# A change to a kernel

A Trainium2 kernel in raw Bass. Each change is traced through the code before it is run; then its result is given, and at the end why.

## The inputs

The reference program's inputs, by name, type and shape:

~~~text
L0_attn_x: float32 [4, 1024, 256]
L0_attn_w_qkv: float32 [768, 256]
L0_attn_w_proj: float32 [256, 256]
L0_attn_b_proj: float32 [256]
L0_attn_q_gamma: float32 [16]
L0_attn_q_beta: float32 [16]
L0_attn_k_gamma: float32 [16]
L0_attn_k_beta: float32 [16]
L0_ffn_w_gate: int32 [768, 256]
L0_ffn_w_up: int32 [768, 256]
L0_ffn_w_down: int32 [256, 768]
L1_attn_w_qkv: float32 [256, 768]
L1_attn_w_out: float32 [256, 256]
L1_attn_head_scales: float32 [8]
L1_ffn_norm_weight: float32 [256]
L1_ffn_router_weight: float32 [16, 256]
L1_ffn_router_bias: float32 [16]
L1_ffn_fc1_weight: float32 [12, 1024, 256]
L1_ffn_fc1_bias: float32 [12, 1024]
L1_ffn_fc2_weight: float32 [12, 256, 1024]
L1_ffn_fc2_bias: float32 [12, 256]
L1_ffn_constant_vectors: float32 [2, 256]
~~~

## The kernel

This version passes the check below. Parts that the changes do not touch are left out, as marked.

~~~python
from contextlib import ExitStack
import numpy as np
import concourse.bass as bass
from concourse import mybir
F32 = mybir.dt.float32
BF16 = mybir.dt.bfloat16
I32 = mybir.dt.int32
U32 = mybir.dt.uint32
ALU = mybir.AluOpType
ACT = mybir.ActivationFunctionType
AX = mybir.AxisListType
P = 128
BATCH, SEQ, DIM = 4, 1024, 256
TOKENS = BATCH * SEQ
TILES = TOKENS // P
TPB = SEQ // P
CD = DIM // P
BLK = 512
TPK = BLK // P
BLOCKS = TOKENS // BLK
PARTS = 3
MASKED = -1.0e30
LN_EPS = 1e-5
E, CAP = 16, 512
SLOT_COLS = 256 + 4
# ... lines 26 to 31 left out
QK_BLK = QK_COLS // P
# ... lines 33 to 40 left out
C_COLS = C_SPARE + TPK
# ... lines 42 to 53 left out
    for at, table in ((C_COS, cos), (C_SIN, sin)):
# ... lines 55 to 63 left out
class Alloc:
    def __init__(self, nc, ctx, phase):
        self.nc, self.ctx, self.phase = nc, ctx, phase
        self.sems = []
        ctx.callback(self.clear)
    def sb(self, name, shape, dt=F32):
        return self.ctx.enter_context(self.nc.sbuf_tensor(f"{self.phase}_{name}", shape, dt))
    def ps(self, name, shape, dt=F32):
        return self.ctx.enter_context(self.nc.psum_tensor(f"{self.phase}_{name}", shape, dt))
    def sem(self, name):
        self.sems.append(self.nc.alloc_semaphore(f"{self.phase}_{name}"))
        return self.sems[-1]
    def clear(self):
        self.nc.clear_and_free_semaphores(self.sems)
        self.nc.all_engine_barrier()
class Overlay:
    def __init__(self, nc, phase):
        self.nc, self.phase, self.end = nc, phase, nc.sbuf_usable_end // 32 * 32
    def sb(self, name, shape, dt=F32):
        self.end -= -(-int(np.prod(shape[1:])) * mybir.dt.size(dt) // 32) * 32
        return self.nc.alloc_sbuf_tensor_at(f"{self.phase}_{name}", shape, dt, offset=self.end)
def phase_qkv0(nc, d, keep, stacks):
    with ExitStack() as ctx:
# ... lines 87 to 96 left out
        eps = a.sb("eps", [P, 1])
# ... lines 98 to 100 left out
        std = a.sb("std", [P, 2, 2 * H0])
        rstd = a.sb("rstd", [P, 2, 2 * H0])
# ... lines 103 to 109 left out
        warm = a.sb("warm", [P, 1])
# ... lines 111 to 116 left out
        eps_set, vaug_zero, vaug_set, neg_set = a.sem("eps_set"), a.sem("vaug_zero"), a.sem("vaug_set"), a.sem("neg_set")
# ... lines 118 to 120 left out
        prep = a.sem("prep")
        qk_ready, v_ready, v_free = a.sem("qk_ready"), a.sem("v_ready"), a.sem("v_free")
        sq_done, red_done, std_done, rstd_done = (a.sem(n) for n in ("sq_done", "red_done", "std_done", "rstd_done"))
        z_done, za_done, zb_done, zs_done, y_done = (a.sem(n) for n in ("z_done", "za_done", "zb_done", "zs_done", "y_done"))
# ... lines 125 to 247 left out
        def _(act):
# ... lines 249 to 255 left out
            def steps(b, lo, hi):
                for k in range(lo, hi):
# ... lines 258 to 273 left out
                    if k < TPB:
                        act.wait_ge(red_done, n + 1)
                        act.activation(std[:, k % 2], ss[:, k % 2], ACT.Sqrt, bias=eps[:, 0:1],
                                       scale=1.0 / D0).then_inc(std_done, 1)
# ... lines 278 to 365 left out
class Shared:
# ... lines 367 to 370 left out
        def sb(name, kb, shape, dt=F32):
            return nc.alloc_sbuf_tensor_at("x_" + name, shape, dt, offset=top + kb * 1024)
# ... lines 373 to 375 left out
        self.sums = sb("sums", 0, [P, 2, CD, BLK])
# ... lines 377 to 384 left out
        self.sums_in = [a.sem(f"sums_in{i}") for i in range(2)]
# ... lines 386 to 395 left out
    def load_sums(self, sp, d, n):
        tok, i = slice(n * BLK, (n + 1) * BLK), n % 2
        sums = d["att0"].rearrange("g (j r) n -> (g j) r n", r=VS0)
# ... lines 399 to 412 left out
class Stacks0:
# ... lines 414 to 419 left out
    def add(self, a, buffers):
# ... lines 421 to 426 left out
    def load(self, sp, d, b, hg, what="qkv"):
        tok = bass.ds(b * SEQ, SEQ)
        for name, stack, side, first_blk in (("q", self.q, 0, 0), ("k", self.k, 1, QK_BLK // 2)):
            if name not in what:
                continue
            for s, pair in enumerate(PAIRS1):
                rows = d["halves0"][pair[side] * QK_BLK + first_blk + hg // 2, (hg % 2) * 64:(hg % 2) * 64 + 64, tok]
# ... lines 434 to 439 left out
def phase_attention0(nc, d, keep, weights, stacks, shared):
    HALVES = SEQ // BLK
    ROUNDS = HALVES * TPB
    UNITS = ROUNDS * G0
# ... lines 444 to 490 left out
        return sum(due(v) for v in range(-UNITS, UNITS)) - UNITS
    def values_after(k):
        v, end, found = quarters_through(k - 1), quarters_through(k), []
# ... lines 494 to 498 left out
    def copied_after(half):
        end = UNITS // HALVES if half == 0 else 0
# ... lines 501 to 505 left out
    with ExitStack() as ctx:
# ... lines 507 to 541 left out
        def _(sp):
            def rows(u):
# ... lines 544 to 899 left out
def phase_ffn0(nc, d, keep, weights, shared):
    with ExitStack() as ctx:
# ... lines 902 to 906 left out
        eps, warm = a.sb("eps", [P, 1]), a.sb("warm", [P, 1])
        sums, shares, xin, sums_in, xin_in = shared.sums, shared.shares, shared.xin, shared.sums_in, shared.xin_in
# ... lines 909 to 921 left out
        stats = a.sb("stats", [P, 2, TPK, 6])
        moments = a.sb("moments", [P, 2, TPK, 2])
        std = a.sb("std", [P, 2, TPK])
        rstd = a.sb("rstd", [P, 2, TPK])
        halves = a.sb("halves", [P, HALVES1, 4, BLK])
        vaug = a.sb("vaug", [P, 2, HG1, TPK, G1, VS1])
        TR = [a.ps(f"TR{i}", [P, BLK]) for i in range(2)]
# ... lines 929 to 932 left out
        prep, vset = a.sem("prep"), a.sem("vset")
# ... lines 934 to 1157 left out
        def _(dve):
# ... lines 1159 to 1172 left out
            def norm(which, src, out, n, done, x_done):
                dve.wait_ge(S["std" + done], n + 1)
                dve.reciprocal(rstd[:, which], std[:, which]).then_inc(S["rstd" + done], 1)
                dve.wait_ge(S["rstd" + done], n + 1)
                for t in range(TPK):
                    dve.tensor_scalar(out[:, t], src[:, t], moments[:, which, t, 0:1], rstd[:, which, t:t + 1],
                                      ALU.subtract, ALU.mult).then_inc(S[x_done], 1)
# ... lines 1180 to 1192 left out
            def step(b, h):
# ... lines 1194 to 1230 left out
                for t in range(TPK):
                    if t == TPK // 2 and (other := lagged(b, h, 0)):
                        low_halves(other[0], x1T, [bank[:] for bank in PG], "x1")
                    if now:
                        n, i, new = now
                        dve.wait_ge(S["downed"], n * TPK + t + 1)
                        dve.tensor_tensor(s2[:, t], x1[:, i, t], PO[t % 2][:, 0:DIM], ALU.add).then_inc(S["summed2"], 1)
# ... lines 1238 to 1247 left out
def load_keys1(sp, d, g, q, k, arrived):
    hg, tok = g % HG1, slice(g // HG1 * SEQ, (g // HG1 + 1) * SEQ)
    for stack, side, first_blk in ((q, 0, 0), (k, 1, 2)):
        for s, pair in enumerate(PAIRS1):
            rows = d["qk1"][pair[side] * 4 + first_blk + hg // 2, (hg % 2) * 64:(hg % 2) * 64 + 64, tok]
            sp.dma_start(stack[s * D1:(s + 1) * D1].bitcast(F32), rows.rearrange("(j p) n -> p j n", p=D1)).then_inc(arrived, 16)
# ... lines 1254 to 1258 left out
E_COPY, E_CONST, E_MLP = 1, 2, 4
MLPS = E - E_MLP
TOP_K = 2
SLOTS = E * CAP
SUM_ROWS = TOKENS + CAP
NOWHERE = float(2 * SLOTS)
class Routed:
    def __init__(self, nc, ctx):
        a = Alloc(nc, ctx, "r")
        self.x3 = a.sb("x3", [P, TILES, DIM])
        self.x3_out, self.last_x3_out = a.sem("x3_out"), a.sem("last_x3_out")
        self.sums_in = [a.sem(f"sums_in{n}") for n in range(BLOCKS)]
    def store(self, eng, d, n, out):
        eng.dma_start(d["sums1"][n * BLK:(n + 1) * BLK, :].rearrange("(t p) c -> p t c", p=P),
                      self.x3[:, n * TPK:(n + 1) * TPK]).then_inc(out, 16)
    def load_sums(self, sp, d, n):
        sp.dma_start(self.x3[:, n * TPK:(n + 1) * TPK].rearrange("p t c -> p (t c)"),
                     d["sums1"][n * BLK:(n + 1) * BLK, :].rearrange("(p t) c -> p (t c)", p=P)).then_inc(self.sums_in[n], 16)
class Routing:
    UNITS = [(0, TPB), (TPB, TPB), (2 * TPB, TPB), (3 * TPB, TPK), (3 * TPB + TPK, TPK)]
# ... lines 1279 to 1302 left out
    def __init__(self, nc, ctx, const, weights, tokens, PM, max_taken, entry):
        a = Alloc(nc, ctx, "e")
        self.tokens, self.PM, self.max_taken, self.entry = tokens, PM, max_taken, entry
        self.iota = const[:, C_IOTA:C_IOTA + E]
        self.sums = [weights.w1[:, p].rearrange("p i (c n) -> p i c n", n=BLK) for p in range(2)]
# ... lines 1308 to 1317 left out
        self.before = a.sb("before", [P, P], BF16)
        self.ones = a.sb("ones", [P, P], BF16)
        self.eps = a.sb("eps", [P, 1])
        self.xn = a.sb("xn", [P, TPB, SLOT_COLS])
        self.stats = a.sb("stats", [P, TPB, 6])
        self.moments = a.sb("moments", [P, TPB, 2])
        self.vareps, self.rvar, self.meansq, self.shift = (a.sb(n, [P, TPB]) for n in ("vareps", "rvar", "meansq", "shift"))
# ... lines 1325 to 1338 left out
        self.sums_in = [a.sem(f"sums_in{i}") for i in range(HPS)]
# ... lines 1340 to 1344 left out
        self.w_in, self.prep, self.seen, self.pool_seen = (a.sem(n) for n in ("w_in", "prep", "seen", "pool_seen"))
        self.var_step = [a.sem(f"var_step{i}") for i in range(2)]
        self.step = [a.sem(f"step{i}") for i in range(2)]
        (self.weighed, self.projected, self.stat, self.aggr, self.rooted, self.unrooted, self.shifted, self.x3_done,
         self.x3_turned, self.logits_ready, self.expd_done, self.counted, self.ranks_ready, self.routed,
         self.xn_done, self.scattered) = (
            a.sem(n) for n in ("weighed", "projected", "stat", "aggr", "rooted", "unrooted", "shifted", "x3_done",
# ... lines 1352 to 1384 left out
        return sum(len(cls.parts(i)) for i in range(u + 1))
# ... lines 1386 to 1401 left out
    def free(self, eng, *name):
        n = self.entry[name]
        eng.wait_ge(self.max_taken[n % 2], n // 2 + 1)
    def taken(self, eng, *name):
        n = self.entry[name]
        eng.wait_ge(self.max_taken[n % 2], n // 2 + 2)
# ... lines 1408 to 1416 left out
    def send_sums(self, sp, outT, g, half):
# ... lines 1418 to 1420 left out
        for j in range(G1):
            rows = slice(j * P // G1, (j + 1) * P // G1)
            sp.dma_start(self.totals[rows, half], outT[j * VS1 + D1:j * VS1 + D1 + 1, half]).then_inc(self.totals_in[half], 16)
        if b > 1:
            sp.wait_ge(self.projected, (b - 1) * HPS)
        for j in range(G1):
            to = (hg * G1 + j) * D1
            sp.dma_start(self.sums[b % 2][to % P:to % P + D1, half, to // P], outT[j * VS1:j * VS1 + D1, half])\
              .then_inc(self.sums_in[half], 16)
# ... lines 1430 to 1435 left out
    def load_shares(self, sp, d, g, half):
# ... lines 1437 to 1442 left out
        to = hg * G1 * D1
        sp.dma_start(self.shares[b % 2][to % P:to % P + G1 * D1, half, to // P], share).then_inc(self.shares_in[half], 16)
# ... lines 1445 to 1458 left out
    def multiply(self, pe, ident, spare, u, k):
# ... lines 1460 to 1462 left out
        if n is not None:
            self.fill(pe, ident, spare, "project", n)
            out = self.bank("project", n)
            if n == 0:
                pe.wait_ge(self.prep, self.PREP)
# ... lines 1468 to 1508 left out
    def activate(self, act, u, k):
# ... lines 1510 to 1512 left out
        if k == self.ROOTS:
            if u == 0:
                act.wait_ge(self.prep, self.PREP)
            act.wait_ge(self.var_step[u % 2], u // 2 * 3 + 3)
            act.activation(self.roots[:, 0, us], self.moments[:, us, 1], ACT.Sqrt, bias=self.eps[:, 0:1])
            act.activation(self.roots[:, 1, us], self.meansq[:, us], ACT.Sqrt, bias=self.eps[:, 0:1]).then_inc(self.rooted, 1)
        for tile in self.tiles_at(u, k, self.NORM):
            t = tile % TPB
            act.wait_ge(self.shifted, u + 1)
            act.activation(self.tokens.x3[:, tile], self.x2[:, t // TPK, t % TPK], ACT.Identity,
                           bias=self.shift[:, t:t + 1], scale=self.rroots[:, 0, t:t + 1]).then_inc(self.x3_done, 1)
# ... lines 1524 to 1531 left out
    def invert_totals(self, dve, g, half):
        dve.wait_ge(self.totals_in[half], self.TOTAL_DMAS * (g + 1))
        dve.reciprocal(self.totals[:, half], self.totals[:, half]).then_inc(self.totals_made[half], 1)
    def choose(self, dve, u, k):
# ... lines 1536 to 1539 left out
        def tiles(row):
            return row.unsqueeze(2).to_broadcast([P, count, E])
        def past(n):
            dve.wait_ge(step, u // 2 * self.STEPS + n)
        for c in range(CD):
            n = self.block_at(u, k - c, self.WEIGH_LAST if u == len(self.UNITS) - 1 else self.WEIGH)
            if n is not None:
                i = n % HPS
                if c == 0:
                    dve.wait_ge(self.sums_in[i], self.SUM_DMAS * HG1 * (b + 1))
                    dve.wait_ge(self.shares_in[i], 16 * HG1 * (b + 1))
                sums = self.sums[b % 2][:, i, c]
                dve.tensor_tensor(sums, sums, self.shares[b % 2][:, i, c], ALU.mult).then_inc(self.weighed, 1)
        for i, first in enumerate(self.STATS[:len(self.blocks(u))]):
            if first <= k < first + 2:
# ... lines 1555 to 1557 left out
                for t in (2 * (k - first), 2 * (k - first) + 1):
                    dve.bn_stats(self.stats[:, n % HPS * TPK + t], self.x2[:, n % HPS, t]).then_inc(self.stat, 1)
# ... lines 1560 to 1567 left out
        if n is not None:
            dve.wait_ge(self.stat, (n + 1) * TPK)
            dve.sem_inc(self.seen, 1)
            for t in range(n % HPS * TPK, (n % HPS + 1) * TPK):
                dve.bn_aggr(self.moments[:, t], self.stats[:, t]).then_inc(self.aggr, 1)
        if k == self.VARIANCE:
            dve.wait_ge(self.aggr, start + count)
            dve.tensor_scalar(self.vareps[:, us], self.moments[:, us, 1], LN_EPS, None, ALU.add).then_inc(var_step, 1)
            dve.wait_ge(var_step, u // 2 * 3 + 1)
            dve.reciprocal(self.rvar[:, us], self.vareps[:, us]).then_inc(var_step, 1)
        if k == self.VARIANCE + 1:
            dve.wait_ge(var_step, u // 2 * 3 + 2)
            dve.tensor_tensor(self.meansq[:, us], self.moments[:, us, 1], self.rvar[:, us], ALU.mult).then_inc(var_step, 1)
        if k == self.DEVIATION:
            if u == 0:
                dve.wait_ge(self.prep, self.PREP)
            dve.wait_ge(self.rooted, u + 1)
            dve.reciprocal(self.rroots[:, :, us], self.roots[:, :, us]).then_inc(self.unrooted, 1)
            dve.wait_ge(self.unrooted, u + 1)
            dve.scalar_tensor_tensor(out=self.shift[:, us], in0=self.moments[:, us, 0], scalar=-1.0, in1=self.rroots[:, 0, us],
                                     op0=ALU.mult, op1=ALU.mult).then_inc(self.shifted, 1)
# ... lines 1589 to 1614 left out
        if k == self.CHOICE + 2:
            past(2)
            dve.tensor_tensor(self.below[:, us], self.logits[:, us], tiles(self.top[:, us]), ALU.subtract).then_inc(step, 1)
        if k == self.EXPS + 1:
            dve.wait_ge(self.expd_done, u + 1)
            dve.tensor_reduce(self.total[:, us], self.expd[:, us], AX.X, ALU.add).then_inc(step, 1)
            past(4)
            dve.reciprocal(self.rtotal[:, us], self.total[:, us]).then_inc(step, 1)
            past(5)
            dve.tensor_tensor(self.prob[:, us], self.expd[:, us], tiles(self.rtotal[:, us]), ALU.mult).then_inc(step, 1)
            past(6)
            dve.sem_inc(self.seen, 1)
        for tile in self.tiles_at(u, k, self.CHOICE + 5):
            t = tile % TPB
            best = dve.max(self.best[:, t], self.prob[:, t])
            if tile == start + count - 1:
                best.then_inc(step, 1)
                past(7)
                dve.sem_inc(self.seen, 1)
# ... lines 1634 to 1653 left out
        if k == self.CHOICE + 11:
            for i in range(3):
                past(11 + i)
                ahead = lead - (1 << i)
                dve.tensor_tensor(self.scan[i + 1][:, lead:lead + count], self.scan[i][:, lead:lead + count],
                                  self.scan[i][:, ahead:ahead + count], ALU.add).then_inc(step, 1)
# ... lines 1660 to 1668 left out
        if k == self.RANKS + 1:
            self.taken(dve, "ranks", u)
            dve.tensor_reduce(self.rank[:, us], self.ranked[:, us], AX.X, ALU.add).then_inc(step, 1)
# ... lines 1672 to 1674 left out
        if k == self.RANKS + 2:
# ... lines 1676 to 1679 left out
            dve.tensor_tensor(self.weight[:, us], self.best[:, us, 0:TOP_K], self.kept[:, us], ALU.mult).then_inc(step, 1)
# ... lines 1681 to 1683 left out
            dve.tensor_tensor(self.wsum[:, us], self.weight[:, us, 0], self.weight[:, us, 1], ALU.add).then_inc(step, 1)
            past(18)
            dve.tensor_tensor(self.to_slot[:, us], self.target[:, us], self.slot[:, us], ALU.add)
            dve.scalar_tensor_tensor(out=self.divisor[:, us], in0=self.wsum[:, us], scalar=0.0, in1=self.wsum[:, us],
                                     op0=ALU.is_le, op1=ALU.add).then_inc(step, 1)
        if k == self.RANKS + 3:
            past(19)
            dve.reciprocal(self.rwsum[:, us], self.divisor[:, us]).then_inc(step, 1)
            past(20)
            dve.tensor_tensor(self.xn[:, us, DIM + 2:DIM + 2 + TOP_K], self.weight[:, us],
                              self.rwsum[:, us].unsqueeze(2).to_broadcast([P, count, TOP_K]), ALU.mult).then_inc(self.routed, 1)
    def prepare(self, pool, const):
# ... lines 1696 to 1700 left out
        last.then_inc(self.prep, 1)
        pool.tensor_copy(self.xn[:, :, DIM], const[:, C_NAMES:C_NAMES + TPB]).then_inc(self.prep, 1)
        pool.tensor_copy(self.before[:], const[:, C_BEFORE:C_BEFORE + P]).then_inc(self.prep, 1)
        pool.wait_ge(self.w_in, self.W_DMAS)
        pool.tensor_tensor(self.wrn[:], self.wr[:], self.nwc[:].to_broadcast([P, CD, E]), ALU.mult).then_inc(self.prep, 1)
    def send(self, pool, d, u, k):
        start, count = self.UNITS[u]
        if self.SCATTER <= k < self.SCATTER + count * TOP_K:
            t, c = (start + (k - self.SCATTER) // TOP_K) % TPB, (k - self.SCATTER) % TOP_K
            if k == self.SCATTER:
                pool.wait_ge(self.routed, u + 1)
                pool.wait_ge(self.xn_done, start + count)
                pool.sem_inc(self.pool_seen, 1)
            pool.indirect_dma_start(out=d["slots"], out_offset=bass.IndirectOffsetOnAxis(
                ap=self.to_slot[:, t, c:c + 1].bitcast(U32), axis=0), in_=self.xn[:, t], in_offset=None,
                bounds_check=SLOTS - 1, oob_is_err=False).then_inc(self.scattered, 16)
FFN = 1024
FC = FFN // P
class ExpertWeights:
# ... lines 1720 to 1724 left out
        self.b2 = a.sb("b2", [P, 2, DIM])
        self.w1_in = [a.sem(f"w1_in{i}") for i in range(2)]
        self.w2_in = [a.sem(f"w2_in{i}") for i in range(2)]
    def load_up(self, eng, d, one, i):
        eng.dma_start(self.w1[:, i], d["L1_ffn_fc1T"][one].rearrange("o (c p) f -> p (o c) f", p=P))\
           .then_inc(self.w1_in[i], 16)
        eng.dma_start(self.b1[:, i], d["L1_ffn_fc1_biasT"][one].rearrange("o p c -> p (o c)")).then_inc(self.w1_in[i], 16)
    def load_down(self, eng, d, one, i):
        eng.dma_start(self.w2[:, i], d["L1_ffn_fc2T"][one].rearrange("o (c p) n -> p (o c) n", p=P))\
           .then_inc(self.w2_in[i], 16)
        eng.dma_start(self.b2[:, i], d["L1_ffn_fc2_bias"][one].to_broadcast([P, DIM])).then_inc(self.w2_in[i], 16)
def experts(nc, ctx, d, keep, weights, tokens, banks):
    ST = CAP // P
    PLAIN = E_MLP - E_COPY
    TR, PH, PY = banks
    WARM = (50, 8)
    a, over = Alloc(nc, ctx, "f"), Overlay(nc, "f")
    ident = keep["const"][:, C_IDENT:C_IDENT + P]
    w1, w2, b1, b2 = weights.w1, weights.w2, weights.b1, weights.b2
    w2_high, w2_low = (over.sb(f"w2_{half}", [P, 2, FC, DIM], F32R) for half in ("high", "low"))
    y = over.sb("y", [P, 2, ST, DIM])
    plain = over.sb("plain", [P, PLAIN, ST, SLOT_COLS])
    constant = over.sb("constant", [P, E_MLP - E_CONST, DIM])
    plain_share = over.sb("plain_share", [P, PLAIN, 2, ST])
    plain_far, plain_coef = (over.sb("plain_" + n, [P, PLAIN, ST]) for n in ("far", "coef"))
    plain_to = over.sb("plain_to", [P, PLAIN, ST], I32)
    share, far = over.sb("share", [P, 2, ST]), over.sb("far", [P, ST])
    coef = over.sb("coef", [P, 2, ST])
    to = over.sb("to", [P, 2, ST], I32)
    warm = over.sb("warm", [P, 1])
    h = over.sb("h", [P, 4, CAP])
    h_high, h_low = (over.sb(f"h_{half}", [P, FC, CAP], F32R) for half in ("high", "low"))
# ... lines 1757 to 1766 stand in the diff
    def over_experts(eng, body, after_first=None):
        for i in range(2):
# ... lines 1769 to 1779 stand in the diff
            e = n if isinstance(s, int) else sp.snap(n)
            at = bass.ds(e * CAP + E_MLP * CAP if isinstance(s, int) else sp.snap(n * CAP + E_MLP * CAP), CAP)
            one = bass.ds(e, 1)
            if not first(s):
                sp.wait_ge(turned, (n - 1) * CD)
                sp.wait_ge(to_ready, n - 1)
            sp.dma_start(x[:, i], d["slots"][at, :].rearrange("(t p) c -> p t c", p=P)).then_inc(x_in[i], 16)
            if not first(s):
                sp.wait_ge(h_cut, (n - 1) * FC)
                weights.load_up(sp, d, one, i)
                sp.wait_ge(y_done, (n - 1) * ST)
                weights.load_down(sp, d, one, i)
        def load_plain():
            rows = d["slots"][E_COPY * CAP:E_MLP * CAP, :].rearrange("(e t p) c -> p e t c", e=PLAIN, p=P)
            for e in range(PLAIN):
                sp.dma_start(plain[:, e], rows[:, e]).then_inc(plain_in, 16)
            for e in range(E_MLP - E_CONST):
# ... lines 1797 to 1805 stand in the diff
            pe.wait_ge(x_in[i], (s + 1) * 16)
            for c in range(CD):
                if not is_first(s, i):
                    pe.wait_ge(x_low, (n - 1) * CD + c + 1)
                for t in range(ST):
                    mm = pe.transpose(TR[c][:, t * P:(t + 1) * P], x[:, i, t, c * P:(c + 1) * P], ident)
                mm.then_inc(turned, 1)
        def up(s, i):
# ... lines 1814 to 1816 left out
            for f in range(FC):
                if not (is_first(s, i) and f < 4):
                    pe.wait_ge(h_cut, n * FC + f - 3)
                at = slice(f * P, (f + 1) * P)
# ... lines 1821 to 1825 left out
        def down(n, i, new):
            pe.wait_ge(w2_done, n + 1)
            for t in range(ST):
                if not (new and t < 2):
                    pe.wait_ge(y_done, n * ST + t - 1)
                at = slice(t * P, (t + 1) * P)
                for f in range(FC):
                    if t == 0:
                        pe.wait_ge(h_left, n * FC + f + 1)
# ... lines 1835 to 1837 left out
                mm.then_inc(y_ready, 1)
        def warm_up():
            pe.matmul(PH[3][:], w1_high[:, 0, 0:P], w1_high[:, 0, 0:CAP], start=True, stop=True)
        def body(s, i):
            turn(s, i)
            if is_first(s, i):
                for k in range(WARM[1]):
                    warm_up()
            else:
                down(s * 2 + i - 1, 1 - i, first(s) and i == 1)
            up(s, i)
# ... lines 1849 to 1853 left out
    def scalar(act):
        def scale_plain(t):
            if t == 0:
                act.wait_ge(plain_in, 16 * (PLAIN + E_MLP - E_CONST))
                act.wait_ge(plain_ready, PLAIN)
            for e in range(PLAIN):
                answer = plain[:, e, t, 0:DIM]
                act.activation(answer, answer if e == 0 else constant[:, e - 1], ACT.Copy,
                               scale=plain_coef[:, e, t:t + 1]).then_inc(plain_scaled, 1)
        def scale(n, i):
            for t in range(ST):
                act.wait_ge(y_done, n * ST + t + 1)
                act.activation(y[:, i, t], y[:, i, t], ACT.Copy, scale=coef[:, i, t:t + 1]).then_inc(y_scaled, 1)
                if isinstance(n, int) and n == 0:
                    scale_plain(t)
        def body(s, i):
            n = s * 2 + i
            for c in range(CD):
                act.wait_ge(turned, n * CD + c + 1)
                act.activation(xT[:, 0, c], TR[c][:], ACT.Copy).then_inc(x_high, 1)
            if not is_first(s, i):
                scale(n - 1, 1 - i)
            for f in range(FC):
                act.wait_ge(h_ready, n * FC + f + 1)
                if not (is_first(s, i) and f < 4):
                    act.wait_ge(h_left, n * FC + f - 3)
                act.activation(h[:, f % 4], PH[f % 4][:], ACT.Gelu, bias=b1[:, i, f:f + 1]).then_inc(h_done, 1)
# ... lines 1881 to 1887 stand in the diff
            pool.indirect_dma_start(out=d["sums1"], out_offset=bass.IndirectOffsetOnAxis(ap=index.bitcast(U32), axis=0),
                                    in_=src, in_offset=None, bounds_check=SUM_ROWS - 1, oob_is_err=True,
                                    compute_op=ALU.add).then_inc(sent, 16)
        def add_plain(n):
            e, t = n // ST, n % ST
# ... lines 1893 to 1916 stand in the diff
        dve.wait_ge(w1_cut, 1)
        dve.tensor_tensor(w1_low[:], w1[:, 0], w1_high[:].bitcast(F32), ALU.subtract).then_inc(w1_done, 1)
    def vector(dve):
        def cut_weights(w, high, low, arrived, times, cut, done, n):
            def take_high():
# ... lines 1922 to 1927 left out
        def destinations(rows, expert, share, far, coef, to, step, steps_before, ready):
            dve.scalar_tensor_tensor(out=far, in0=rows[:, :, DIM], scalar=0.0, in1=spare, op0=ALU.is_le, op1=ALU.mult)
            dve.scalar_tensor_tensor(out=share[:, 0], in0=rows[:, :, DIM + 1], scalar=expert, in1=rows[:, :, DIM + 2],
                                     op0=ALU.is_equal, op1=ALU.mult)
            dve.scalar_tensor_tensor(out=share[:, 1], in0=rows[:, :, DIM + 1], scalar=expert, in1=rows[:, :, DIM + 3],
                                     op0=ALU.not_equal, op1=ALU.mult).then_inc(step, 1)
            dve.wait_ge(step, steps_before + 1)
            dve.scalar_tensor_tensor(out=to, in0=rows[:, :, DIM], scalar=-1.0, in1=far, op0=ALU.add, op1=ALU.add)
            dve.tensor_tensor(coef, share[:, 0], share[:, 1], ALU.add).then_inc(ready, 1)
        spare = keep["const"][:, C_SPARE:C_SPARE + ST]
        def numbers(n):
            return keep["const"][:, bass.ds(C_IOTA + E_MLP + n if isinstance(n, int) else dve.snap(n + (C_IOTA + E_MLP)), 1)]
        def plain_destinations():
            dve.wait_ge(plain_in, 16 * (PLAIN + E_MLP - E_CONST))
# ... lines 1942 to 1948 stand in the diff
            dve.tensor_tensor(y[:, i, t], b2[:, i], PY[t % 2][:], ALU.add).then_inc(y_done, 1)
        def body(s, i):
            n = s * 2 + i
            cuts = (cut_weights(w1[:, i], w1_high[:], w1_low[:], weights.w1_in[i], (s + 1) * 32, w1_cut, w1_done, n)
                    + cut_weights(w2[:, i], w2_high[:, i], w2_low[:, i], weights.w2_in[i], (s + 1) * 32, w2_cut, w2_done, n))
            for c in range(CD):
                dve.wait_ge(x_high, n * CD + c + 1)
                dve.tensor_tensor(xT[:, 1, c], TR[c][:], xT[:, 0, c].bitcast(F32), ALU.subtract).then_inc(x_low, 1)
            if is_first(s, i):
                for cut in cuts[2:]:
                    cut()
# ... lines 1960 to 2036 stand in the diff
    BUFS = HG1
    GROUPS = BATCH * HG1
    RING = 8
    SBANKS, MTILES = 3, 2
    STEP_LIST = [(qt, kh) for qt in range(TPB) for kh in range(qt // TPK + 1)]
    ROUND_LIST = [(half, kt) for half in range(HPS) for kt in range((half + 1) * TPK)]
    STEPS, ROUNDS = len(STEP_LIST), len(ROUND_LIST)
    UNITS = ROUNDS * G1
    HALF_ROUNDS = [sum(1 for r in ROUND_LIST if r[0] <= half) for half in range(HPS)]
# ... lines 2046 to 2055 left out
    assert STEPS % MTILES == 0 and LAPS % SBANKS == 0 and UNITS % RING == 0 and ROUNDS % PAIRED == 0
# ... lines 2057 to 2060 left out
    def exps_before(at):
        return sum(place(s) < at for s in range(UNITS)) - sum(place(s) - LAPS >= at for s in range(UNITS))
    def masks_through(r):
        return sum(G1 for i in range(r + 1) if DIAGONAL[i])
# ... lines 2065 to 2080 left out
    with ExitStack() as ctx:
        a = Alloc(nc, ctx, "d")
        const = keep["const"]
# ... lines 2084 to 2102 left out
        max_scores = a.sem("max_scores")
        max_taken = [a.sem(f"max_taken{i}") for i in range(MTILES)]
        m_step, m_cut, m_turned, m_copied, rows_in = (
            a.sem(n) for n in ("m_step", "m_cut", "m_turned", "m_copied", "rows_in"))
        scores, exped, masked, pv_done, out_copied = (
            a.sem(n) for n in ("scores", "exped", "masked", "pv_done", "out_copied"))
# ... lines 2109 to 2116 stand in the diff
            return q0, (half + 1) * BLK - q0
        def keys(qt, kh):
            return min(BLK, (qt + 1) * P - kh * BLK)
        @block.sync
        def _(sp):
            def load(g):
# ... lines 2123 to 2125 left out
            def rows(g):
# ... lines 2127 to 2130 left out
            def sums(g, half):
                sp.wait_ge(out_copied, g * HPS + half + 2)
                route.send_sums(sp, outT, g, half)
            sp.wait_ge(shared.ffn_stored, shared.FFN_DMAS)
            load(1)
            rows(0)
            load(2)
            route.load_weights(sp, d)
            for g in range(GROUPS):
                if g > 0:
                    sums(g - 1, 1)
                    route.load_shares(sp, d, g - 1, 0)
                    route.store_shares(sp, d, g - 1, 1)
                sums(g, 0)
                if g + 1 < GROUPS:
                    rows(g + 1)
# ... lines 2147 to 2152 left out
                if g == GROUPS - 3:
                    route.wait_sums_free(sp, BATCH - 2)
                    weights.load_up(sp, d, bass.ds(0, 1), 0)
                if g == GROUPS - 2:
                    route.wait_shares_free(sp, BATCH - 2)
                    weights.load_down(sp, d, bass.ds(0, 1), 0)
                route.store_shares(sp, d, g, 0)
            route.load_shares(sp, d, GROUPS - 1, 0)
            sums(GROUPS - 1, 1)
            route.store_shares(sp, d, GROUPS - 1, 1)
            route.load_shares(sp, d, GROUPS - 1, 1)
            for n in range((BATCH - 1) * HPS, BLOCKS):
                sp.wait_ge(route.x3_done, (n + 1) * TPK)
                tokens.store(sp, d, n, tokens.last_x3_out)
            route.wait_sums_free(sp, BATCH - 1)
            route.wait_shares_free(sp, BATCH - 1)
            weights.load_up(sp, d, bass.ds(1, 1), 1)
# ... lines 2170 to 2176 stand in the diff
            pe.wait_ge(setup, 2)
            def max_product(g, t, j):
                qt, kh = STEP_LIST[t]
                w = keys(qt, kh)
                diagonal = kh == qt // TPK
                n = entry["max", g, t]
# ... lines 2183 to 2289 left out
        def _(act):
            act.sem_inc(exped, SBANKS)
            act.sem_inc(out_copied, 1)
            def copy_rows(g):
                act.wait_ge(m_turned, g + 1)
                act.activation(mrows[:], PT[0:HALVES1 * G1 * TPB], ACT.Copy).then_inc(m_copied, 1)
            def copy_out(g, half):
                act.wait_ge(pv_done, g * ROUNDS + HALF_ROUNDS[half] + RING // G1)
                if g > 0:
                    act.wait_ge(route.sums_in[half], g * route.SUM_DMAS)
                    act.wait_ge(route.totals_made[half], g)
                act.activation(outT[:, half], PO[:], ACT.Copy).then_inc(out_copied, 1)
# ... lines 2302 to 2311 left out
            for T in range(TICKS):
# ... lines 2313 to 2316 left out
                        if s == PAIRED * G1 and g > 0:
                            copy_out(g - 1, 1)
                        if s == (HALF_ROUNDS[0] + PAIRED) * G1:
                            copy_out(g, 0)
                if T == GROUPS * ROUNDS:
                    copy_out(GROUPS - 1, 1)
# ... lines 2323 to 2329 stand in the diff
                dve.sem_inc(max_taken[i], 1)
            for i, at in enumerate((C_IDENT, C_MASK_Q)):
                dve.tensor_copy(fixed[:, i], const[:, at:at + P])
            dve.memset(mx[:], -3.0e38).then_inc(setup, 1)
            dve.memset(mhalves[:], 0.0).then_inc(setup, 1)
            dve.wait_ge(setup, 2)
# ... lines 2336 to 2356 left out
            for T in range(TICKS):
# ... lines 2358 to 2363 left out
                    route.invert_totals(dve, g, 0)
                if 0 < g <= GROUPS and i == (LATE_TOTALS[1] if g < GROUPS else 2):
                    route.invert_totals(dve, g - 1, 1)
                if T == GROUPS * ROUNDS + 2:
                    cut_first(dve)
# ... lines 2369 to 2375 stand in the diff
    d["shares1"] = nc.dram_tensor("shares1", [H1, TOKENS], F32).ap()
    d["halves0"] = nc.dram_tensor("halves0", [HALVES1 * QK_BLK, P, TOKENS], F32).ap()
    with ExitStack() as ctx:
        keep = {"const": ctx.enter_context(nc.sbuf_tensor("const", [P, C_COLS], F32))}
        shared = Shared(nc, ctx)
        with ExitStack() as layer0:
            weights = Layer0Weights(nc, layer0)
            with ExitStack() as attention:
                stacks = Stacks0(nc, attention, shared)
                phase_qkv0(nc, d, keep, stacks)
                phase_attention0(nc, d, keep, weights, stacks, shared)
            phase_ffn0(nc, d, keep, weights, shared)
        with ExitStack() as layer1:
            weights = ExpertWeights(nc, layer1)
            tokens = Routed(nc, layer1)
            phase_layer1(nc, d, keep, weights, tokens, shared)
def layout(inputs):
    a = {name: np.ascontiguousarray(inputs[name]) for name in inputs}
    out = {"constants": constants()}
    x = a["L0_attn_x"].reshape(TOKENS, DIM)
# ... lines 2396 to 2435 left out
~~~

## The check

Each version is built for the chip and then run in the instruction-level simulator with its race detector on. The run must end, and the outputs must be finite and agree with the reference within bounds. A version can fail by a data race, a semaphore race, a deadlock, NaN or inf, wrong values, a read of memory that it has not written, or a refusal by the build. The simulator fills memory that was never written with NaN and refuses most reads of bytes that still belong to an earlier tile. The race detector takes semaphore waits and drains, with what follows from them, as order. Queue order serves between TensorE's matmuls and transposes, except in the row-tile case below; on another engine it does not order a compute instruction's write after an earlier compute instruction's read, whatever the distance. It also counts as data races, when nothing orders them, two engines on one PSUM bank and 32-partition quadrant, reads included; two matmuls from different row tiles of one tiling mode into one bank and quadrant; and two Pool instructions in which different Q7 cores both read or both write the same 16 partitions, the cores being counted from each operand's start partition. A wait on an engine's compute instruction covers its earlier compute instructions. Most reads of SBUF or PSUM bytes last written under another tensor's name are refused, padding included.

## Change 1, to the kernel above

~~~diff
--- before.py
+++ after.py
@@ -1757,10 +1757,27 @@
     x = over.sb("x", [P, 2, ST, SLOT_COLS])
     xT = over.sb("xT", [P, HALVES1, CD, CAP], F32R)
     w1_high, w1_low = (over.sb(f"w1_{half}", [P, CD, FFN], F32R) for half in ("high", "low"))
+    eps = over.sb("eps", [P, 1])
+    stats, last_stats = over.sb("stats", [P, TILES, 6]), over.sb("last_stats", [P, ST, 6])
+    moments, last_moments = over.sb("moments", [P, TILES, 2]), over.sb("last_moments", [P, ST, 2])
+    std, rstd, shift = (over.sb(n, [P, TILES]) for n in ("std", "rstd", "shift"))
+    last_std, last_rstd, last_shift = (over.sb("last_" + n, [P, ST]) for n in ("std", "rstd", "shift"))
+    LAST = MLPS - 1
+    ALL_ADDS = 16 * (LAST * (ST + 1) + 1)
+    PAIRS = BLOCKS // 2
+    PAIR = 2 * TPK
+    POOLS = (3, 6, 7)
+    rows, bias = x[:, 0], plain[:, 0]
+    sums = tokens.x3
     x_in = [a.sem(f"x_in{i}") for i in range(2)]
     turned, x_high, x_low, w1_cut, w1_done, w2_cut, w2_done, h_ready, h_done, h_cut, h_left, y_ready, y_done = (
         a.sem(n) for n in ("turned", "x_high", "x_low", "w1_cut", "w1_done", "w2_cut", "w2_done", "h_ready", "h_done",
                            "h_cut", "h_left", "y_ready", "y_done"))
+    eps_set, gathered, bias_scaled, based, stat, aggr, std_done, rstd_step, rstd_done, act_normed, pool_normed, out_done = (
+        a.sem(n) for n in ("eps_set", "gathered", "bias_scaled", "based", "stat", "aggr", "std_done", "rstd_step", "rstd_done",
+                           "act_normed", "pool_normed", "out_done"))
+    last_stat, last_aggr, last_std_done, last_rstd_step, last_rstd_done, last_normed, last_out = (
+        a.sem("last_" + n) for n in ("stat", "aggr", "std_done", "rstd_step", "rstd_done", "normed", "out"))
     plain_in, plain_step, plain_ready, plain_scaled, name_step, to_ready, y_scaled, y_free, pool_seen, sent = (
         a.sem(n) for n in ("plain_in", "plain_step", "plain_ready", "plain_scaled", "name_step", "to_ready", "y_scaled",
                            "y_free", "pool_seen", "sent"))
@@ -1769,11 +1786,19 @@
             body(0, i)
             if after_first and i == 0:
                 after_first()
-        with eng.Fori(1, MLPS // 2) as e:
+        with eng.Fori(1, MLPS // 2 - 1) as e:
             for i in range(2):
                 body(e, i)
+        for i in range(2):
+            body(MLPS // 2 - 1, i)
     def is_first(s, i):
         return first(s) and i == 0
+    def is_last(s, i):
+        return isinstance(s, int) and s * 2 + i == LAST
+    def act_tile(t):
+        return t % PAIR not in POOLS
+    def pair(n):
+        return slice(n * PAIR, (n + 1) * PAIR)
     def sync(sp):
         def load(s, i):
             n = s * 2 + i
@@ -1797,9 +1822,15 @@
                 sp.dma_start(constant[:, e], d["L1_ffn_constant_vectors"][e:e + 1, :].to_broadcast([P, DIM]))\
                   .then_inc(plain_in, 16)
         over_experts(sp, load, load_plain)
-        sp.wait_ge(sent, 16 * MLPS * (ST + 1))
+        sp.wait_ge(sent, ALL_ADDS)
         for n in range(BLOCKS):
             tokens.load_sums(sp, d, n)
+        for n in range(BLOCKS):
+            sp.wait_ge(act_normed, sum(act_tile(t) for t in range((n + 1) * TPK)))
+            sp.wait_ge(pool_normed, sum(not act_tile(t) for t in range((n + 1) * TPK)))
+            out = d["out"][n * BLK:(n + 1) * BLK, :].rearrange("(p t) c -> p t c", p=P)
+            sp.dma_start(out, sums[:, n * TPK:(n + 1) * TPK]).then_inc(out_done, 16)
+        sp.wait_ge(out_done, 16 * BLOCKS)
     def tensor(pe):
         def turn(s, i):
             n = s * 2 + i
@@ -1881,7 +1912,25 @@
                 act.activation(h_high[:, f], PH[f % 4][:], ACT.Gelu, bias=b1[:, i, f:f + 1]).then_inc(h_cut, 1)
         act.activation(warm[:], keep["const"][:, 0:1], ACT.Gelu)
         over_experts(act, body)
-        scale(MLPS - 1, (MLPS - 1) % 2)
+        act.wait_ge(sent, ALL_ADDS)
+        for t in range(ST):
+            act.activation(bias[:, t, 0:DIM], b2[:, LAST % 2], ACT.Copy, scale=coef[:, LAST % 2, t:t + 1])\
+               .then_inc(bias_scaled, 1)
+        act.wait_ge(eps_set, 1)
+        for n in range(PAIRS):
+            act.wait_ge(aggr, (n + 1) * PAIR)
+            act.activation(std[:, pair(n)], moments[:, pair(n), 1], ACT.Sqrt, bias=eps[:, 0:1]).then_inc(std_done, 1)
+            act.wait_ge(rstd_done, n + 1)
+            for t in range(n * PAIR, (n + 1) * PAIR):
+                if act_tile(t):
+                    act.activation(sums[:, t], sums[:, t], ACT.Identity, bias=shift[:, t:t + 1], scale=rstd[:, t:t + 1])\
+                       .then_inc(act_normed, 1)
+        act.wait_ge(last_aggr, ST)
+        act.activation(last_std[:], last_moments[:, :, 1], ACT.Sqrt, bias=eps[:, 0:1]).then_inc(last_std_done, 1)
+        act.wait_ge(last_rstd_done, 1)
+        for t in range(ST):
+            act.activation(y[:, LAST % 2, t], y[:, LAST % 2, t], ACT.Identity, bias=last_shift[:, t:t + 1],
+                           scale=last_rstd[:, t:t + 1]).then_inc(last_normed, 1)
     def gpsimd(pool):
         pool.sem_inc(y_free, 2)
         def add(src, index):
@@ -1893,24 +1942,48 @@
             pool.wait_ge(plain_ready, PLAIN)
             pool.wait_ge(plain_scaled, PLAIN * ST)
             add(plain[:, e, t, 0:DIM], plain_to[:, e, t:t + 1])
-        assert PLAIN * ST == MLPS
+        assert PLAIN * ST == LAST + 1
         pool.wait_ge(tokens.x3_out, 16 * (BLOCKS - HPS))
         pool.wait_ge(tokens.last_x3_out, 16 * HPS)
-        for n in range(MLPS):
+        for n in range(LAST):
             i = n % 2
             if n > 0:
-                pool.wait_ge(sent, 16 * n * (ST + 1))
-                add_plain(n)
                 pool.wait_ge(sent, 16 * (n * (ST + 1) + 1))
+                add_plain(n + 1)
+                pool.wait_ge(sent, 16 * (n * (ST + 1) + 2))
             pool.wait_ge(to_ready, n + 1)
             for t in range(ST):
                 pool.wait_ge(y_scaled, n * ST + t + 1)
                 pool.sem_inc(pool_seen, 1)
                 add(y[:, i, t], to[:, i, t:t + 1])
-            pool.wait_ge(sent, 16 * ((n + 1) * (ST + 1) - (n == 0)))
+            pool.wait_ge(sent, 16 * (n + 1) * (ST + 1) + (16 if n > 0 else -16))
             pool.sem_inc(y_free, 1)
             if n == 0:
-                add_plain(0)
+                for part in range(2):
+                    add_plain(part)
+        pool.wait_ge(to_ready, LAST + 1)
+        for t in range(ST):
+            pool.indirect_dma_start(out=rows[:, t, 0:DIM], out_offset=None, in_=d["sums1"][0:TOKENS, :],
+                                    in_offset=bass.IndirectOffsetOnAxis(ap=to[:, LAST % 2, t:t + 1].bitcast(U32), axis=0),
+                                    bounds_check=TOKENS - 1, oob_is_err=False).then_inc(gathered, 16)
+        pool.wait_ge(gathered, 16 * ST)
+        for t in range(ST):
+            pool.wait_ge(bias_scaled, t + 1)
+            pool.tensor_tensor(rows[:, t, 0:DIM], rows[:, t, 0:DIM], bias[:, t, 0:DIM], ALU.add).then_inc(based, 1)
+        for n in range(PAIRS):
+            pool.wait_ge(rstd_done, n + 1)
+            for t in range(n * PAIR, (n + 1) * PAIR):
+                if not act_tile(t):
+                    pool.tensor_scalar(sums[:, t], sums[:, t], rstd[:, t:t + 1], shift[:, t:t + 1], ALU.mult, ALU.add)\
+                        .then_inc(pool_normed, 1)
+        pool.wait_ge(out_done, 16 * BLOCKS)
+        for t in range(ST):
+            pool.wait_ge(last_normed, t + 1)
+            pool.sem_inc(pool_seen, 1)
+            pool.indirect_dma_start(out=d["out"], out_offset=bass.IndirectOffsetOnAxis(
+                ap=to[:, LAST % 2, t:t + 1].bitcast(U32), axis=0), in_=y[:, LAST % 2, t], in_offset=None,
+                bounds_check=TOKENS - 1, oob_is_err=False).then_inc(last_out, 16)
+        pool.wait_ge(last_out, 16 * ST)
     def cut_first(dve):
         dve.wait_ge(weights.w1_in[0], 32)
         dve.tensor_copy(w1_high[:], w1[:, 0]).then_inc(w1_cut, 1)
@@ -1942,7 +2015,45 @@
             for e in range(PLAIN):
                 destinations(plain[:, e], float(E_COPY + e), plain_share[:, e], plain_far[:, e], plain_coef[:, e],
                              plain_to[:, e], plain_step, e, plain_ready)
-        def sums(n, i, t):
+        def measure(t):
+            if t % TPK == 0:
+                dve.wait_ge(tokens.sums_in[t // TPK], 16)
+            dve.bn_stats(stats[:, t], sums[:, t]).then_inc(stat, 1)
+        def summarize(n):
+            for t in range(n * TPK, (n + 1) * TPK):
+                dve.wait_ge(stat, t + 1)
+                dve.bn_aggr(moments[:, t], stats[:, t]).then_inc(aggr, 1)
+        def scale(n):
+            dve.wait_ge(std_done, n + 1)
+            dve.reciprocal(rstd[:, pair(n)], std[:, pair(n)]).then_inc(rstd_step, 1)
+            dve.wait_ge(rstd_step, n + 1)
+            dve.scalar_tensor_tensor(out=shift[:, pair(n)], in0=moments[:, pair(n), 0], scalar=-1.0,
+                                     in1=rstd[:, pair(n)], op0=ALU.mult, op1=ALU.mult).then_inc(rstd_done, 1)
+        def block_of_sums(n):
+            for t in range(n * TPK, (n + 1) * TPK):
+                measure(t)
+            summarize(n)
+        def last_sums(t):
+            i = LAST % 2
+            if t == 0:
+                dve.wait_ge(y_free, LAST + 1)
+            dve.wait_ge(based, t + 1)
+            dve.wait_ge(y_ready, LAST * ST + t + 1)
+            dve.scalar_tensor_tensor(out=y[:, i, t], in0=PY[t % 2][:], scalar=coef[:, i, t:t + 1], in1=rows[:, t, 0:DIM],
+                                     op0=ALU.mult, op1=ALU.add).then_inc(y_done, 1)
+        def last_norm():
+            for t in range(ST):
+                dve.wait_ge(y_done, LAST * ST + t + 1)
+                dve.bn_stats(last_stats[:, t], y[:, LAST % 2, t]).then_inc(last_stat, 1)
+            for t in range(ST):
+                dve.wait_ge(last_stat, t + 1)
+                dve.bn_aggr(last_moments[:, t], last_stats[:, t]).then_inc(last_aggr, 1)
+            dve.wait_ge(last_std_done, 1)
+            dve.reciprocal(last_rstd[:], last_std[:]).then_inc(last_rstd_step, 1)
+            dve.wait_ge(last_rstd_step, 1)
+            dve.scalar_tensor_tensor(out=last_shift[:], in0=last_moments[:, :, 0], scalar=-1.0, in1=last_rstd[:],
+                                     op0=ALU.mult, op1=ALU.mult).then_inc(last_rstd_done, 1)
+        def add_bias(n, i, t):
             if t == 0:
                 dve.wait_ge(y_free, n + 1)
             dve.wait_ge(y_ready, n * ST + t + 1)
@@ -1960,77 +2071,36 @@
             for t in range(ST):
                 if not is_first(s, i):
                     cuts[t]()
-                    sums(n - 1, 1 - i, t)
+                    add_bias(n - 1, 1 - i, t)
             dve.wait_ge(y_free, n + 1)
             destinations(x[:, i], numbers(n), share[:], far[:], coef[:, i], to[:, i], name_step, n, to_ready)
             for f in range(FC):
                 dve.wait_ge(h_cut, n * FC + f + 1)
                 dve.tensor_tensor(h_low[:, f], h[:, f % 4], h_high[:, f].bitcast(F32), ALU.subtract)\
                    .then_inc(h_left, 1)
+                if is_last(s, i) and f in (FC - 3, FC - 2):
+                    for t in range(2):
+                        measure((f - FC + 3) * 2 + t)
+        dve.memset(eps[:], LN_EPS).then_inc(eps_set, 1)
         over_experts(dve, body, plain_destinations)
-        for t in range(ST):
-            sums(MLPS - 1, (MLPS - 1) % 2, t)
-    return sync, tensor, scalar, gpsimd, vector, cut_first, over.end
-def combine(nc, ctx, d, tokens, end):
-    a, over = Alloc(nc, ctx, "g"), Overlay(nc, "g")
-    over.end = end
-    x3 = tokens.x3
-    eps = over.sb("eps", [P, 1])
-    warm = over.sb("warm", [P, 1])
-    stats = over.sb("stats", [P, TILES, 6])
-    moments = over.sb("moments", [P, TILES, 2])
-    std = over.sb("std", [P, TILES])
-    rstd = over.sb("rstd", [P, TILES])
-    shift = over.sb("shift", [P, TILES])
-    prep, out_done = a.sem("prep"), a.sem("out_done")
-    stat, aggr, std_done, rstd_step, rstd_done, y_done = (
-        a.sem(n) for n in ("stat", "aggr", "std_done", "rstd_step", "rstd_done", "y_done"))
-    def tiles(n):
-        return slice(n * TPK, (n + 1) * TPK)
-    def sync(sp):
-        for n in range(BLOCKS):
-            pieces = 2 if n == BLOCKS - 1 else 1
-            for k in range(pieces):
-                at = slice(k * TPK // pieces, (k + 1) * TPK // pieces)
-                sp.wait_ge(y_done, n * TPK + at.stop)
-                rows = d["out"][n * BLK:(n + 1) * BLK, :].rearrange("(p t) c -> p t c", p=P)
-                sp.dma_start(rows[:, at], x3[:, n * TPK + at.start:n * TPK + at.stop]).then_inc(out_done, 16)
-        sp.wait_ge(out_done, 16 * (BLOCKS + 1))
-    def scalar(act):
-        act.wait_ge(prep, 1)
-        act.activation(warm[:], eps[:], ACT.Sqrt)
-        def norm(n):
-            act.wait_ge(rstd_done, n + 1)
-            for t in range(n * TPK, (n + 1) * TPK):
-                act.activation(x3[:, t], x3[:, t], ACT.Identity, bias=shift[:, t:t + 1], scale=rstd[:, t:t + 1])\
-                   .then_inc(y_done, 1)
-        for n in range(BLOCKS):
-            act.wait_ge(aggr, (n + 1) * TPK)
-            act.activation(std[:, tiles(n)], moments[:, tiles(n), 1], ACT.Sqrt, bias=eps[:, 0:1]).then_inc(std_done, 1)
-            if n > 0:
-                norm(n - 1)
-        norm(BLOCKS - 1)
-    def vector(dve):
-        dve.memset(eps[:], LN_EPS).then_inc(prep, 1)
-        def measure(n):
-            dve.wait_ge(tokens.sums_in[n], 16)
-            for t in range(n * TPK, (n + 1) * TPK):
-                dve.bn_stats(stats[:, t], x3[:, t]).then_inc(stat, 1)
-            for t in range(n * TPK, (n + 1) * TPK):
-                dve.wait_ge(stat, t + 1)
-                dve.bn_aggr(moments[:, t], stats[:, t]).then_inc(aggr, 1)
-        def scale(n):
-            dve.wait_ge(std_done, n + 1)
-            dve.reciprocal(rstd[:, tiles(n)], std[:, tiles(n)]).then_inc(rstd_step, 1)
-            dve.wait_ge(rstd_step, n + 1)
-            dve.scalar_tensor_tensor(out=shift[:, tiles(n)], in0=moments[:, tiles(n), 0], scalar=-1.0,
-                                     in1=rstd[:, tiles(n)], op0=ALU.mult, op1=ALU.mult).then_inc(rstd_done, 1)
-        for n in range(BLOCKS):
-            measure(n)
-            if n > 0:
-                scale(n - 1)
-        scale(BLOCKS - 1)
-    return sync, scalar, vector
+        summarize(0)
+        block_of_sums(1)
+        last_sums(0)
+        scale(0)
+        block_of_sums(2)
+        last_sums(1)
+        block_of_sums(3)
+        scale(1)
+        block_of_sums(4)
+        last_sums(2)
+        block_of_sums(5)
+        last_sums(3)
+        scale(2)
+        block_of_sums(6)
+        block_of_sums(7)
+        scale(3)
+        last_norm()
+    return sync, tensor, scalar, gpsimd, vector, cut_first
 def phase_layer1(nc, d, keep, weights, tokens, shared):
     K = len(PAIRS1) * D1
     KM = K + HALVES1
@@ -2109,8 +2179,7 @@
         route = Routing(nc, ctx, const, weights, tokens, PM, max_taken, entry)
         banks = ([PM[0][:, c] for c in range(CD)], [PM[1][:, 0], PM[1][:, 1], PS[0][:], PS[1][:]],
                  [PS[2][:, 0:DIM], PO[:, 0:DIM]])
-        experts_sp, experts_pe, experts_act, experts_pool, experts_dve, cut_first, end = experts(nc, ctx, d, keep, weights, tokens, banks)
-        combine_sp, combine_act, combine_dve = combine(nc, ctx, d, tokens, end)
+        experts_sp, experts_pe, experts_act, experts_pool, experts_dve, cut_first = experts(nc, ctx, d, keep, weights, tokens, banks)
         block = ctx.enter_context(nc.Block())
         def queries(half, kt):
             q0 = max(half * BLK, kt * P)
@@ -2170,7 +2239,6 @@
             weights.load_down(sp, d, bass.ds(1, 1), 1)
             sp.wait_ge(route.scattered, 16 * TOP_K * TILES)
             experts_sp(sp)
-            combine_sp(sp)
         @block.tensor
         def _(pe):
             pe.sem_inc(pv_done, RING // G1)
@@ -2323,7 +2391,6 @@
                 for u, k in Routing.at(T, Routing.LAST_ACT):
                     route.activate(act, u, k)
             experts_act(act)
-            combine_act(act)
         @block.vector
         def _(dve):
             for i in range(MTILES):
@@ -2369,7 +2436,6 @@
                 for u, k in Routing.at(T, Routing.LAST_DVE):
                     route.choose(dve, u, k)
             experts_dve(dve)
-            combine_dve(dve)
 def program(nc, d):
     d["shares0"] = nc.dram_tensor("shares0", [H0, TOKENS], F32).ap()
     d["sums1"] = nc.dram_tensor("sums1", [SUM_ROWS, DIM], F32).ap()
~~~

### Trace

1. Hunks in order.
- Hunk 1: overlay tensors `eps`, `stats`, `moments`, `std`, `rstd`, `shift` and their `last_` forms; aliases `rows = x[:, 0]`, `bias = plain[:, 0]`, `sums = tokens.x3`; 19 semaphores.
- Hunk 2: `Fori(1, 5)`, then `body(5, i)` with an integer `s`; helpers.
- Hunk 3: SP waits `sent` for `ALL_ADDS`, loads sums, stores `out` per block.
- Hunk 4: ACT tail with bias, square roots, norms.
- Hunk 5: Pool adds reordered; gather, base add, norm tiles, final scatter.
- Hunks 6 and 7: DVE measuring, `last_sums`, `last_norm`; `combine` removed.
- Remaining hunks: its calls removed.

2. Constants: MLPS = 12, LAST = 11, ST = 4, FC = 8, BLOCKS = 8, PAIRS = 4, PAIR = 8, ALL_ADDS = 16*(11*5+1) = 896, which is 56 adds. Issued adds: 11*4 = 44 for experts 0..10, plus plain 0, 1 and then 2..11 = 12. The total is 56, and PLAIN*ST = 3*4 = 12 meets the assert.

3. Pool waits on `sent`. n=0: four adds, wait 80-16 = 64. Then plain 0 and 1 make 96. n=1: wait 16*6 = 96, plain 2, wait 112, four adds, wait 160+16 = 176. n=2 starts at 16*11 = 176. n=10: start 816, plain 11, wait 832, four adds, wait 880+16 = 896. Each wait equals everything issued, so no partial DMA count can meet it.

4. Could plain adds 0 and 1, now in flight together, lose an addition? The skill page on DMA says an accumulate beside another access of the same bytes loses data. They are `e=0, t=0` and `e=0, t=1`: slots of one expert, where a token holds at most one slot, and `spare` has its own column per `t` for empty slots. SUM_ROWS has CAP = 512 = ST*P extra rows. The four adds of any expert already rely on the same distinctness. Rows are disjoint.

5. Integer `s = 5`. `first` is defined in lines left out; every other test (`isinstance(n, int) and n == 0`) checks the value too, and nothing printed makes `first(5)` true. In `load`, `e = 10`, `one = bass.ds(10, 1)`; `numbers(11)` uses the integer slice. The w1 and w2 waits `(s + 1) * 32` = 192 match six pairs of DMAs.

6. Cycle through DVE? At n=11, f=5 DVE calls `measure(0)`, which waits `sums_in[0]`. That needs SP past 896, hence `y_scaled` for expert 10, which ACT makes in `body(5, 1)` before its Gelu loop, from `add_bias(10, 0, t)` done before DVE's f loop. ACT's last `h_left` wait is 88+7-3 = 92, given by DVE at f=3, before the measure. No circle forms.

7. Tail of DVE. `last_sums(0)` waits `y_free` 12: 2 plus ten increments, n=0..9, so the old `y[:, 1]` and `to[:, 1]` DMAs of expert 9 are finished. It waits `based` 1: Pool needs `to_ready` 12 (DVE, earlier), 64 of `gathered`, and `bias_scaled` from ACT, which depends on nothing DVE still owes. PE at t=2 waits `y_done` 45, given by `last_sums(0)`; t=3 waits 46, by `last_sums(1)`. `scale(0)` waits `std_done` 1; ACT needs `aggr` 8, done after `block_of_sums(1)`. `scale(1)` follows block 3 (16), `scale(2)` block 5 (24), `scale(3)` block 7 (32). Everything can proceed.

8. Bias operands: ACT reads `coef[:, 1]` and `b2[:, 1]` without `to_ready`. Is that ordered? Its wait on `h_left` 92 is on DVE instructions issued after `destinations(11)` and after the w2 cuts that wait both w2 DMAs; such a wait covers earlier ones. The write of `bias` over `plain[:, 0]` follows `sent` 896, so the plain DMA reads are finished. DVE's own later read of `coef` follows `based`, which follows `to_ready` 12.

9. Gather target `x[:, 0]`: previous readers are the transposes of expert 10 and `destinations(10)`. Pool's `to_ready` 12 follows DVE's `x_high` wait, ACT's `turned` wait, and so PE. Indices at or above TOKENS are skipped with `oob_is_err=False`; those rows keep expert 10's token values, finite and under the name `x`. Their results are skipped by the last scatter too. The sums read are complete, since Pool waited 896.

10. Arithmetic: sum + coef*b2 + coef*PY equals the removed `(b2+PY)*coef` plus sum. The stt reads one PSUM input, writes SBUF; Pool touches only SBUF. Shift is -mean*rstd for both engines; ACT and Pool compute x*rstd + shift.

11. In-place norms: `rstd_done` follows `std_done`, `aggr`, `stat`, so `bn_stats` reads are over. SP waits both counters; block 0 needs ACT 3, Pool 1; block 1 adds tiles 4 and 5 to ACT, 6 and 7 to Pool, giving 5 and 3; the last block gives 20 and 12, all that are issued. The Pool scatter to `out` waits `out_done` 128, then `last_normed`, and waits its own 64. Its overwrite therefore lands last, on unique rows.

12. `last_norm`: every `bn_stats` has its `y_done` wait, each aggregate its `last_stat`; ACT rewrites `y[:, 1]` after `last_rstd_done`. Moments read again by DVE are covered through `last_std_done`.

13. Overlay: removed tensors took 1472 bytes, new ones 32+768+96+256+32+384+96 = 1664, so 192 more at the bottom. The total is not formable, and the growth is small. The DVE memset of `eps` comes earlier than the old one: might attention or routing data lie there? It sits just below `w1_low`, which `cut_first` writes earlier still; the memset comes after all `route.choose` calls, whose inputs depend on the last attention output. The buffer beneath is in left-out lines. No printed line shows a live reader.

14. Semaphores: 19 new against 8 removed; the total is not formable, and no printed line shows the limit near.

15. Forecast: no printed fault was found. The riskiest new access is the gather into `x[:, 0]` with reuse of `plain[:, 0]`, closed by `pool.wait_ge(to_ready, LAST + 1)` and the `ALL_ADDS` waits. The remaining doubt is the early `eps` memset and the unseen `first`.

Verdict before the run: it passes the check (chance of passing: 80 in 100).

### Result

The version passed the check. It also gave the right result on a Trainium2 chip.

## Why change 1 passed

A near version was refused by the build:

~~~text
ValueError: I-22696: Engine Pool is invalid for TensorScalarPtr instruction. Must be DVE. A scalar_tensor_tensor runs only on the Vector engine (DVE), and the compiler refuses the program. Use nc.vector.scalar_tensor_tensor
  line 2453, in program: phase_layer1(nc, d, keep, weights, tokens, shared)
  line 2323, in phase_layer1: @block.gpsimd
  line 2352, in _: experts_pool(pool)
  line 1967, in gpsimd: pool.scalar_tensor_tensor(out=rows[:, t, 0:DIM], in0=b2[:, LAST % 2], scalar=coef[:, LAST % 2, t:t + 1],
~~~

From that version to this one:

~~~diff
--- before.py
+++ after.py
@@ -1768,5 +1768,5 @@
     PAIR = 2 * TPK
     POOLS = (3, 6, 7)
-    rows = x[:, 0]
+    rows, bias = x[:, 0], plain[:, 0]
     sums = tokens.x3
     x_in = [a.sem(f"x_in{i}") for i in range(2)]
@@ -1774,6 +1774,6 @@
         a.sem(n) for n in ("turned", "x_high", "x_low", "w1_cut", "w1_done", "w2_cut", "w2_done", "h_ready", "h_done",
                            "h_cut", "h_left", "y_ready", "y_done"))
-    eps_set, gathered, based, stat, aggr, std_done, rstd_step, rstd_done, act_normed, pool_normed, out_done = (
-        a.sem(n) for n in ("eps_set", "gathered", "based", "stat", "aggr", "std_done", "rstd_step", "rstd_done",
+    eps_set, gathered, bias_scaled, based, stat, aggr, std_done, rstd_step, rstd_done, act_normed, pool_normed, out_done = (
+        a.sem(n) for n in ("eps_set", "gathered", "bias_scaled", "based", "stat", "aggr", "std_done", "rstd_step", "rstd_done",
                            "act_normed", "pool_normed", "out_done"))
     last_stat, last_aggr, last_std_done, last_rstd_step, last_rstd_done, last_normed, last_out = (
@@ -1913,4 +1913,8 @@
         act.activation(warm[:], keep["const"][:, 0:1], ACT.Gelu)
         over_experts(act, body)
+        act.wait_ge(sent, ALL_ADDS)
+        for t in range(ST):
+            act.activation(bias[:, t, 0:DIM], b2[:, LAST % 2], ACT.Copy, scale=coef[:, LAST % 2, t:t + 1])\
+               .then_inc(bias_scaled, 1)
         act.wait_ge(eps_set, 1)
         for n in range(PAIRS):
@@ -1960,11 +1964,11 @@
         pool.wait_ge(to_ready, LAST + 1)
         for t in range(ST):
-            pool.indirect_dma_start(out=rows[:, t, 0:DIM], out_offset=None, in_=d["sums1"],
+            pool.indirect_dma_start(out=rows[:, t, 0:DIM], out_offset=None, in_=d["sums1"][0:TOKENS, :],
                                     in_offset=bass.IndirectOffsetOnAxis(ap=to[:, LAST % 2, t:t + 1].bitcast(U32), axis=0),
                                     bounds_check=TOKENS - 1, oob_is_err=False).then_inc(gathered, 16)
+        pool.wait_ge(gathered, 16 * ST)
         for t in range(ST):
-            pool.wait_ge(gathered, 16 * ST)
-            pool.scalar_tensor_tensor(out=rows[:, t, 0:DIM], in0=b2[:, LAST % 2], scalar=coef[:, LAST % 2, t:t + 1],
-                                      in1=rows[:, t, 0:DIM], op0=ALU.mult, op1=ALU.add).then_inc(based, 1)
+            pool.wait_ge(bias_scaled, t + 1)
+            pool.tensor_tensor(rows[:, t, 0:DIM], rows[:, t, 0:DIM], bias[:, t, 0:DIM], ALU.add).then_inc(based, 1)
         for n in range(PAIRS):
             pool.wait_ge(rstd_done, n + 1)
~~~

The place where this version could most easily have broken is the base for the last expert's rows, gathered sum plus `coef` times `b2`, formed off the Vector queue. The near version formed it in one `pool.scalar_tensor_tensor(out=rows[:, t, 0:DIM], in0=b2[:, LAST % 2], ...)`. The build refused that very line: "Engine Pool is invalid for TensorScalarPtr instruction. Must be DVE". The rule comes from the message.

This version splits the work. ScalarE computes `act.activation(bias[:, t, 0:DIM], b2[:, LAST % 2], ACT.Copy, scale=coef[...])`. Pool only adds: `pool.tensor_tensor(rows[:, t, 0:DIM], rows[:, t, 0:DIM], bias[:, t, 0:DIM], ALU.add)`.

The split needs order of its own. `bias` is `plain[:, 0]`, whose rows the plain adds read. `act.wait_ge(sent, ALL_ADDS)` waits for 896 = 16 * 56, every add issued, before ScalarE overwrites them. Pool then waits `gathered` at 64 and `bias_scaled` at `t + 1` before its add, and `based` carries the result to `last_sums`. The remaining `scalar_tensor_tensor` calls in the change are issued through `dve`.

The near version was refused before running, so another differing line, its `in_=d["sums1"]` in place of this version's `in_=d["sums1"][0:TOKENS, :]`, is not shown by any run to matter.

The trace in hindsight. The forecast was right. One sentence of step 5 is too wide: `isinstance(s, int)` in `load` and `isinstance(n, int)` in `numbers` test only the type, not the value. That does no harm, since both then take the plain integer. Steps 3, 8 and 9 carry the pass: the `sent` totals 64, 96, 176 and 896 recount, and the gather into `x[:, 0]` and the reuse of `plain[:, 0]` are ordered. Step 10 came nearest to the near version's fault, but "Pool touches only SBUF" tests only memory; whether each operation may run on Pool was left unchecked. Steps 5, 13 and 14 rested on left-out lines: `first`, the bytes beneath `eps`, and the space and semaphore totals. The pass settles those for the simulator and build, and the separate chip run gave the right result. Step 4 also relied on table contents and slot assignment that are not printed in full.

To carry over. When elementwise work is moved to the Pool queue, check that each operation is allowed on that engine as well as that its operands are in SBUF; a `scalar_tensor_tensor` is refused there. If the work is split over ScalarE and Pool instead, check the waits that protect the borrowed buffer.
